# A change to a kernel

A Trainium2 kernel in raw Bass. Each change is traced through the code before it is run; then its result is given, and at the end why.

## The inputs

The reference program's inputs, by name, type and shape:

~~~text
L0_attn_x: float32 [2, 4096, 256]
L0_attn_time_mix_k: float32 [256]
L0_attn_time_mix_v: float32 [256]
L0_attn_time_mix_r: float32 [256]
L0_attn_W_k: float32 [256, 256]
L0_attn_W_v: float32 [256, 256]
L0_attn_W_r: float32 [256, 256]
L0_attn_W_o: float32 [256, 256]
L0_attn_time_decay: float32 [256]
L0_attn_time_first: float32 [256]
L0_ffn_w1_w: float32 [1024, 256]
L0_ffn_w1_s: float32 [1024]
L0_ffn_w2_w: float32 [1024, 256]
L0_ffn_w2_s: float32 [1024]
L0_ffn_h1_w: float32 [1024, 1024]
L0_ffn_h1_s: float32 [1024]
L0_ffn_h2_w: float32 [1024, 1024]
L0_ffn_h2_s: float32 [1024]
L0_ffn_w3_w: float32 [256, 1024]
L0_ffn_w3_s: float32 [256]
~~~

## The kernel

This version passes the check below. Parts that the changes do not touch are left out, as marked.

~~~python
import itertools
from contextlib import ExitStack
import numpy as np
from concourse import mybir
F32 = mybir.dt.float32
F32R = mybir.dt.float32r
BF16 = mybir.dt.bfloat16
U16 = mybir.dt.uint16
I32 = mybir.dt.int32
ALU = mybir.AluOpType
ACT = mybir.ActivationFunctionType
AX_X = mybir.AxisListType.X
P = 128
# ... lines 14 to 23 left out
class Tally:
    def __init__(self, ctx, nc, name, per, unit=1, ahead=1, like=None):
        self.sem = like.sem if like else ctx.enter_context(nc.semaphore(name))
# ... lines 27 to 29 left out
    def at(self, tile, k=None):
        k = self.per if k is None else k
        return tile * (self.per * self.unit) + (self.ahead * self.per + k) * self.unit
# ... lines 33 to 35 left out
class Chain:
    def __init__(self, ctx, nc, name, per=0):
        self.sem = ctx.enter_context(nc.semaphore(name))
        self.per, self.n = per, 0
    def link(self, instruction):
        instruction.then_inc(self.sem, 1)
        self.n += 1
# ... lines 43 to 48 left out
    def __init__(self, ctx, nc, chunks, seqs, halves, seg, banks, tok, dve_chain, pool_chain, ahead, seqs_ahead, like=None):
        n_seqs, blocks = len(seqs), len(seqs) * halves
        self.seqs = slice(seqs[0], seqs[-1] + 1)
        self.pairs = seqs
        self.blocks = range(seqs[0] * halves, (seqs[-1] + 1) * halves)
        self.cols = slice(seqs[0] * seg, (seqs[-1] + 1) * seg)
        self.banks, self.tok = banks, tok
# ... lines 56 to 61 left out
        self.pe_kvr = by_chunk("pe_kvr", 3 * chunks, like and like.pe_kvr)
        self.pe_wo = by_seq("pe_wo", n_seqs, like and like.pe_wo)
        self.pe_x2T = by_chunk("pe_x2T", chunks, like and like.pe_x2T)
        self.act_x = by_chunk("act_x", 2 + chunks, like and like.act_x)
        self.act_kvr = by_chunk("act_kvr", 3 * chunks, like and like.act_kvr)
        self.act_exp = by_chunk("act_exp", 5, like and like.act_exp)
        self.act_x2 = by_chunk("act_x2", chunks, like and like.act_x2)
        self.act_seed = by_seq("act_seed", n_seqs, like and like.act_seed)
        self.act_x1 = by_seq("act_x1", n_seqs, like and like.act_x1)
        self.act_norm1 = by_seq("act_norm1", blocks, like and like.act_norm1)
        self.act_norm2 = by_seq("act_norm2", blocks, like and like.act_norm2)
        self.dve_mix = by_chunk("dve_mix", 3 * chunks, like and like.dve_mix)
# ... lines 74 to 79 left out
def build(nc, x, vectors, w_mix, w_ffn, s3, out):
    n_seq, T, D = x.shape
    DC = D // P
    H = 1024
    HC = H // P
    TILE = 512
    SEG = TILE // n_seq
    HALVES = SEG // P
    NB = TILE // P
    NT = T // SEG
# ... lines 90 to 92 left out
    HALF = Q // 2
    QC = HC // 2
    STEPS, SLOTS = 7, 7
    HALF_STEPS = 2 * 2 * STEPS
# ... lines 97 to 100 left out
    out_tiles = out.rearrange("n (i h p) d -> n i p h d", h=HALVES, p=P)
    with ExitStack() as ctx:
        def sb(name, shape, dt=F32):
            return ctx.enter_context(nc.sbuf_tensor(name, shape, dt))
        def overlay(name, shape, dt):
            with nc.sbuf_tensor(name, shape, dt) as t:
# ... lines 107 to 112 left out
        DONE = (2, 4, 6, 17, 23)
# ... lines 114 to 119 left out
        seq = sb("seq", [P, DC, n_seq, SEG + 1])
# ... lines 121 to 127 left out
        v_sb = sb("v_sb", [P, DC, TILE])
        x1_next = sb("x1_next", [P, NB, D])
# ... lines 130 to 140 left out
        s3_row = sb("s3_row", [P, D])
        ident = sb("ident", [P, P])
        carry_x = sb("carry_x", [P, DC, n_seq, 1])
        carry_p = sb("carry_p", [P, DC, n_seq, 1])
# ... lines 145 to 160 left out
        acc0, acc1, acc2 = (ctx.enter_context(nc.psum_tensor(f"acc{i}", [P, 1024], F32)) for i in range(3))
        att = ctx.enter_context(nc.psum_tensor("att", [P, 1024], F32))
        BANK = [t[:, 512 * h:512 * (h + 1)] for t in (acc0, acc1, acc2, att) for h in range(2)]
        PAIRS = [(BANK[a], BANK[a + 1]) for a in (0, 4, 6, 2, 0, 4, 2, 4)]
        REUSE = {4: 1, 5: 2, 6: 4, 7: 6}
        KVR_BANK = [2, 3, 0, 1, 2, 3]
        X = [acc0, acc2]
        Y = [acc2, acc0]
        Z = acc1
        B11, T1, B21, B22, T2, T3, T4, B12 = range(8)
# ... lines 171 to 177 stand in the diff
        PLAIN_BANKS = [((acc2, att), (acc0, acc1)), ((acc2, acc0), (acc2, acc0))]
        GATE_BANKS = [[BANK[b] for b in order] for order in ((4, 5, 6, 7, 2, 3, 1, 6), (0, 1, 4, 5, 2, 3, 4, 5))]
# ... lines 180 to 185 stand in the diff
        def flat(slot):
            return slot.rearrange("p c o -> p (c o)").bitcast(F32)
        scratch = nc.dram_tensor("scratch", [2, STEPS + 1, 2, P, HALF], F32, kind="Internal").ap()
        w_plain = nc.dram_tensor("w_plain", [P, W3], F32, kind="Internal").ap()
        tmk, tmv, tmr, decay, first = (vec[:, DC * j:DC * (j + 1)] for j in range(5))
        s1, s2, sh1, sh2 = (vec[:, 5 * DC + HC * j:5 * DC + HC * (j + 1)] for j in range(4))
        norm_ch = norm[:].rearrange("p (c t) -> p c t", c=DC)
        out_tok = mix_v[:].rearrange("p c t -> p (c t)").rearrange("p (b d) -> p b d", b=NB)
# ... lines 194 to 197 left out
        now, before = seq[:, :, :, 1:], seq[:, :, :, 0:SEG]
# ... lines 199 to 205 left out
        ld_const = ctx.enter_context(nc.semaphore("ld_const"))
        ld_first = [ctx.enter_context(nc.semaphore(f"ld_first{n}")) for n in range(n_seq)]
        ld_w, through_w3, ld_s3 = (ctx.enter_context(nc.semaphore(n)) for n in ("ld_w", "through_w3", "ld_s3"))
        ld_raw = [[ctx.enter_context(nc.semaphore(f"ld_raw{l + 1}_{k}")) for k in range(4)] for l in range(2)]
        ld_eighth = [ctx.enter_context(nc.semaphore(f"ld_eighth{l + 1}")) for l in range(2)]
        sums = [ctx.enter_context(nc.semaphore(f"sums{l + 1}")) for l in range(2)]
        st_block = [[ctx.enter_context(nc.semaphore(f"st_block{l + 1}_{k}")) for k in range(4)] for l in range(2)]
        st_sum = [[ctx.enter_context(nc.semaphore(f"st_sum{l + 1}_{k}")) for k in range(4)] for l in range(2)]
        setup_pool = ctx.enter_context(nc.semaphore("setup_pool"))
        setup_dve = ctx.enter_context(nc.semaphore("setup_dve"))
        setup_ident = ctx.enter_context(nc.semaphore("setup_ident"))
        spare = ctx.enter_context(nc.semaphore("spare"))
        flag_sum = ctx.enter_context(nc.semaphore("flag_sum"))
        flag_set = ctx.enter_context(nc.semaphore("flag_set"))
        low_done = ctx.enter_context(nc.semaphore("low_done"))
        ld_stage = ctx.enter_context(nc.semaphore("ld_stage"))
# ... lines 222 to 230 left out
        FIRST = [Mixing(ctx, nc, DC, range(1), HALVES, SEG, FIRST_BANKS[0], by_block(norm_first), *first_chains, ahead=0, seqs_ahead=0)]
        FIRST.append(Mixing(ctx, nc, DC, range(1, 2), HALVES, SEG, FIRST_BANKS[1], by_block(norm_first), *first_chains, ahead=1, seqs_ahead=1,
                            like=FIRST[0]))
        WHOLE = Mixing(ctx, nc, DC, range(n_seq), HALVES, SEG, [BANK[b] for b in (6, 7, 6, 7)], by_block(norm[:]),
                       Chain(ctx, nc, "dve_chain", 40), Chain(ctx, nc, "pool_chain", 28), ahead=1, seqs_ahead=0, like=FIRST[0])
        pe_a, pe_b, pe_half, pe_w3 = (tally(n, k) for n, k in (("pe_a", HC), ("pe_b", HC), ("pe_half", HALF_STEPS), ("pe_w3", 2)))
# ... lines 237 to 242 left out
        act_g11, act_g12, act_g22, act_g21 = (tally(n, 2 * QC) for n in ("act_g11", "act_g12", "act_g22", "act_g21"))
# ... lines 244 to 246 left out
        dve_loB11, dve_loT1, dve_loT23, dve_loB22, dve_loB21, dve_loT4 = (tally(f"dve_lo{n}", 1) for n in (
            "B11", "T1", "T23", "B22", "B21", "T4"))
        act_hiG11, act_hiG12, act_hiG22, act_hiG21 = (tally(f"act_hiG{n}", 1) for n in (11, 12, 22, 21))
        dve_loG11, dve_loG12, dve_loG22, dve_loG21 = (tally(f"dve_loG{n}", 1) for n in (11, 12, 22, 21))
        dve_fin = tally("dve_fin", 2)
        dve_seed, pool_rstd = tally("dve_seed", 2), tally("pool_rstd", 2)
        ld_ring = [tally(f"ld_ring{k}", USES, 16) for k in range(SLOTS)]
        ld_x = tally("ld_x", n_seq, 16)
# ... lines 255 to 261 stand in the diff
        first_y = ctx.enter_context(nc.semaphore("first_y"))
        first_moments = ctx.enter_context(nc.semaphore("first_moments"))
        first_seed = ctx.enter_context(nc.semaphore("first_seed"))
        first_rstd = ctx.enter_context(nc.semaphore("first_rstd"))
# ... lines 266 to 271 left out
        def _(sp):
# ... lines 273 to 281 left out
            def keep_x1(t, parts=None):
                sp.wait_ge(WHOLE.act_x1.sem, WHOLE.act_x1.at(t))
                stand_alone(sp, spare, t)
                for n in range(n_seq):
                    st_x1.add(sp.dma_start(out_tiles[n, t], x1_next[:, HALVES * n:HALVES * (n + 1), :]))
            def stored(i):
                sp.wait_ge(st_out.sem, st_out.at(i))
# ... lines 289 to 297 stand in the diff
                    src = AREA[block][:, HALF * (n % 2):HALF * (n % 2 + 1)]
                    sp.wait_ge(ld_raw[0][block], 16)
                else:
                    src = scratch[1, PLAIN_WEIGHTS[n // 2], n % 2]
                    sp.wait_ge(st_block[1][n // 2], 16)
                if n < SLOTS:
# ... lines 304 to 313 stand in the diff
                    if l == 0:
                        load_plain(1, n)
                    else:
                        sp.sem_inc(ld_ring[n].sem, (USES - 2) * 16)
                        load_ring(n)
            def to_scratch(l, step, src, stored):
                sp.dma_start(scratch[l, step].rearrange("h p f -> p h f"), src.rearrange("p (h f) -> p h f", h=2)).then_inc(stored, 16)
# ... lines 321 to 331 left out
            def store_sum(l, k):
                step, src = ((S1, S1_), (S3, S3_), (S2, S2_), (S4, S4_))[k]
                sp.wait_ge(sums[l], k + 1)
                to_scratch(l, step, src, st_sum[l][k])
            for n in range(n_seq):
                sp.dma_start(x_in[:, HALVES * n:HALVES * (n + 1), :], x_tiles[n, 0]).then_inc(ld_first[n], 16)
# ... lines 338 to 356 left out
            sp.dma_start(s3_row[:], s3.broadcast_to([P, D])).then_inc(ld_s3, 16)
            for n in range(n_seq):
                sp.wait_ge(ld_first[n], 16)
            sp.sem_inc(ld_x.sem, 2 * 16 * n_seq)
            load_x(1)
            keep_blocks(1, range(4))
            store_sum(0, 0)
# ... lines 364 to 379 stand in the diff
            sp.wait_ge(low_done, DONE[3] + 2)
            sp.wait_ge(st_sum[0][3], 16)
            load_area(1, A12_)
            for k in range(4):
                store_sum(1, k)
            load_x(2)
            refill_plain(1, range(SLOTS))
            keep_x1(1)
            stored(0)
            with sp.Fori(1, NT - 2) as i:
                refill(i)
# ... lines 391 to 403 stand in the diff
                t.start(pe)
            def keep_warm(n, moving, bank=BANK[3]):
                bank = bank[:, 0:moving.free_size()]
                for _ in range(n):
                    pe.matmul(bank, ident[:], moving, start=True, stop=True)
            def transposed(s, bank, b, c):
                return pe.transpose(bank[:, b * P:(b + 1) * P], s.tok[:, b, c * P:(c + 1) * P], ident[:])
# ... lines 411 to 416 left out
            def project(s, t, chunks=range(3 * DC)):
                for j in chunks:
                    which, e = divmod(j, DC)
                    src = (mix_k, mix_v, mix_r)[which]
                    pe.wait_ge(s.dve_mix.sem, s.dve_mix.at(t, (which + 1) * DC))
                    if s is WHOLE and j >= 2:
                        pe.wait_ge(s.act_kvr.sem, s.act_kvr.at(t, j - 1))
                    elif j >= 4:
                        pe.wait_ge(s.act_kvr.sem, s.act_kvr.at(t, j - 3))
                    for c in range(DC):
                        mm = pe.matmul(s.banks[KVR_BANK[j]][:, s.cols], wm[:, which, c, e * P:(e + 1) * P], src[:, c, s.cols],
                                       start=(c == 0), stop=(c == DC - 1))
                    s.pe_kvr.add(mm)
            def project_out(s, t):
                pe.wait_ge(s.act_seed.sem, s.act_seed.at(t))
                if s is not WHOLE:
                    for c in range(DC):
                        if c == 0:
                            pe.wait_ge(first_y, 1 + FIRST.index(s))
# ... lines 436 to 451 left out
            def transpose_x2(s, t):
                pe.wait_ge(s.act_x1.sem, s.act_x1.at(t))
# ... lines 454 to 466 left out
            def mlp(exact, part):
# ... lines 468 to 470 left out
                def gate(i, chunks=range(HC)):
                    pe.wait_ge(WHOLE.dve_x2.sem, WHOLE.dve_x2.at(i))
                    for m, j in itertools.product(chunks, range(2)):
# ... lines 474 to 481 left out
                        w, done, bank = (w1, w2)[j], (pe_a, pe_b)[j], PAIRS[m][j]
                        for c in range(DC):
                            pe.matmul(bank[:], w[:, c, m * P:(m + 1) * P], act(x2_hi[:, c, :]), start=(c == 0), stop=False)
# ... lines 485 to 491 stand in the diff
                        n = 2 * STEPS * l + 2 * s + h
                        pe.wait_ge(ld_ring[n % SLOTS].sem, ld_ring[n % SLOTS].at(i, n // SLOTS + 1))
                        if l == 0 and k == T4:
                            pe.wait_ge(dve_lo6.sem, dve_lo6.at(i))
                        elif l == 0:
                            rest = {B11: dve_lo01, T1: dve_lo01, B21: dve_lo23, B22: dve_lo23, T2: dve_lo45, T3: dve_lo45}[k]
# ... lines 498 to 511 left out
                def free(i, l, k):
                    if l == 0 and k in (B11, T1):
                        pe.wait_ge(dve_prod.sem, dve_prod.at(i, {B11: 5, T1: 7}[k]))
                    if l == 1 and k == B11:
                        pe.wait_ge(act_g11.sem, act_g11.at(i, QC))
                    if l == 1 and k == T1:
                        pe.wait_ge(dve_c12.sem, dve_c12.at(i, 1))
                    if k in (B21, T2):
                        pe.wait_ge(act_p1.sem, act_p1.at(i, l + 1))
                    if k == B22:
                        pe.wait_ge(act_p5.sem, act_p5.at(i, l + 1))
                    if k == T3:
# ... lines 524 to 531 stand in the diff
                                  skip_group_check=True)
                        mm = pe.matmul(bank, act(op_lo[:, k, c, at:at + P]), w3[:, chunks + c, :], start=False,
                                       stop=(chunks > 0 and c == QC - 1), skip_group_check=True)
                    return mm
                def last(i, between=None):
                    pe.wait_ge(dve_c12.sem, dve_c12.at(i))
                    pe.wait_ge(dve_loG12.sem, dve_loG12.at(i))
                    accumulate(2, T1, 0, True)
                    accumulate(3, T1, 0, False)
                    pe.wait_ge(dve_loG22.sem, dve_loG22.at(i))
# ... lines 542 to 551 stand in the diff
                def sum_flags(k):
                    pe.wait_ge(low_done, DONE[k])
# ... lines 554 to 559 stand in the diff
                    accumulate(1, B11, 0, False)
                    pe.wait_ge(dve_loG21.sem, dve_loG21.at(0))
                    accumulate(0, B21, QC, False)
                    pe_w3.add(accumulate(1, B21, QC, False))
                    transpose_x2(WHOLE, 1)
# ... lines 565 to 571 stand in the diff
                def gate_first(n, chunks=range(HC)):
                    s = FIRST[n]
                    pe.wait_ge(s.dve_x2.sem, s.dve_x2.at(0))
                    for m in chunks:
                        bank = GATE_BANKS[n][m]
                        if n == 0 and m == 0:
                            pe.wait_ge(ld_w, 16 * 2)
                        if n == 0 and m in (4, 5):
                            pe.wait_ge(FIRST[1].act_kvr.sem, FIRST[1].act_kvr.at(0, m + 1))
# ... lines 581 to 594 left out
                def plain(l, s, block, halves=(0, 1)):
                    k, bank = PLAIN_OPERANDS[block % 2][s], PLAIN_BANKS[l][s][block // 2]
# ... lines 597 to 646 left out
                if part == 2:
# ... lines 648 to 654 left out
                    transpose_x(WHOLE, 1)
                    plain(0, 1, 0, [1])
                    plain(0, 1, 1)
# ... lines 658 to 666 stand in the diff
                        plain(1, 0, block)
                    plain(1, 1, 0)
                    plain(1, 1, 1)
# ... lines 670 to 675 left out
                pe.sem_inc(pe_half.sem, HALF_STEPS - PLAIN_STEPS)
# ... lines 677 to 712 left out
            early_seq, late_seq = FIRST
# ... lines 714 to 719 left out
            pe.wait_ge(early_seq.act_kvr.sem, early_seq.act_kvr.at(0))
# ... lines 721 to 723 left out
            pe.wait_ge(early_seq.act_x1.sem, early_seq.act_x1.at(0))
            pe.wait_ge(setup_dve, 1)
            pe.wait_ge(low_done, DONE[0])
# ... lines 727 to 764 left out
        def _(act):
# ... lines 766 to 771 left out
            def ln1(s, t):
                if s is WHOLE:
                    act.wait_ge(pool_rstd.sem, pool_rstd.at(t - 1, 1))
                else:
                    act.wait_ge(*((first_moments, 1), (first_rstd, 1))[FIRST.index(s)])
                normalise(s, x_in, s.act_norm1)
            def ln2(s, t):
# ... lines 779 to 782 left out
                else:
                    act.wait_ge(first_moments, 2 + FIRST.index(s))
                act.wait_ge(s.act_x1.sem, s.act_x1.at(t))
                normalise(s, x1_next, s.act_norm2)
            def copy_x(s, t):
                if s is WHOLE:
                    act.wait_ge(s.pool_num.sem, s.pool_num.at(t - 1))
                    act.wait_ge(s.act_x.sem, s.act_x.at(t - 1))
                s.act_x.add(act.activation(seq[:, :, s.seqs, 0:1], carry_x[:, :, s.seqs], ACT.Copy))
                for c in range(DC):
                    act.wait_ge(s.pe_xT.sem, s.pe_xT.at(t, c + 1))
                    s.act_x.add(act.activation(now[:, c, s.seqs], s.banks[c][:].rearrange("p (n t) -> p n t", n=n_seq)[:, s.seqs], ACT.Copy))
                act.wait_ge(s.act_x.sem, s.act_x.at(t, 3))
                s.act_x.add(act.activation(carry_x[:, :, s.seqs], seq[:, :, s.seqs, SEG:SEG + 1], ACT.Copy))
            def copy_kvr(s, t, chunks=range(3 * DC)):
# ... lines 798 to 803 stand in the diff
                ap, sign = ((fresh, -1.0), (norm_ch, 1.0), (mix_v, 1.0), (mix_k, -1.0))[k]
                s.act_exp.add(act.activation(ap[:, :, s.cols], ap[:, :, s.cols], ACT.Exp, scale=sign))
            def exp_r(s, t):
                act.wait_ge(s.act_kvr.sem, s.act_kvr.at(t))
                s.act_exp.add(act.activation(r_sb[:, :, s.cols], r_sb[:, :, s.cols], ACT.Exp, scale=-1.0))
            def seed_x(s, t):
                act.wait_ge(s.act_kvr.sem, s.act_kvr.at(t))
# ... lines 811 to 819 left out
            def copy_x1(s, t):
                if s is WHOLE:
                    act.wait_ge(st_x1.sem, st_x1.at(t - 1))
                if s is not WHOLE:
                    first_bank, second_bank = WO_BANKS[FIRST.index(s)]
                    act.wait_ge(first_wo, 1 + FIRST.index(s))
                    act.activation(x1_next[:, s.blocks[0], :], first_bank[:, s.cols], ACT.Copy).then_inc(first_x1, 1)
# ... lines 827 to 848 left out
            def hi23(i, g):
                act.wait_ge(dve_prod.sem, dve_prod.at(i, QC + 2 * g + 2))
                hi(slice(B21, B22 + 1), PAIR_OF[g], act_hi23)
            def hi45(i, g):
                act.wait_ge(dve_t23.sem, dve_t23.at(i, g + 1))
                hi(slice(T2, T3 + 1), PAIR_OF[g], act_hi45)
            def hi6(i):
# ... lines 856 to 862 stand in the diff
                if l == 0:
                    act.wait_ge(dve_prod.sem, dve_prod.at(i))
# ... lines 865 to 867 left out
            def p5(i, l):
                part(i, l, T1, Z, C22, act_p5)
# ... lines 870 to 873 left out
            def g12(i, l):
                act.wait_ge(dve_c12.sem, dve_c12.at(i, l + 1))
                for c in range(QC):
                    gelu(l, B12, parts[:, C12, c, :], c, c, act_g12)
            def g22(i, l):
                act.wait_ge(dve_c22.sem, dve_c22.at(i, l + 1))
# ... lines 880 to 886 stand in the diff
                act.wait_ge(pe_half.sem, pe_half.at(i, 2 * STEPS * (l + 1)))
                for c in range(QC):
                    gelu(l, B21, X[l][:, c * SEG:(c + 1) * SEG], c, QC + c, act_g21)
            def hiB11(i):
                act.wait_ge(act_g11.sem, act_g11.at(i, QC))
                hi(B11, ALL, act_hiB11)
# ... lines 893 to 907 left out
            def hiG12(i):
                act.wait_ge(act_g12.sem, act_g12.at(i))
# ... lines 910 to 928 left out
            def gelu_plain(l, row, s):
                done = ((act_g11, act_g12), (act_g21, act_g22))[row][s]
                src, block = PLAIN_BANKS[l][s][row], PLAIN_OPERANDS[row][s]
                if s == 0:
                    act.wait_ge(first_rows.sem, first_rows.at(0, 2 * l + row + 1))
                else:
                    act.wait_ge(pe_half.sem, pe_half.at(0, 8 * l + 4 * row + 4))
                for c in range(QC):
                    gelu(l, block, src[:, c * SEG:(c + 1) * SEG], c, row * QC + c, done)
            checked = [0]
# ... lines 939 to 950 left out
            def check_half(n):
                sem, value = (ld_ring[n].sem, ld_ring[n].at(0, 2)) if n < SLOTS else (ld_eighth[1], 16)
                check_piece(CHECK_AT[3] + n, flat(PLAIN_SLOTS[1][n]), sem, value)
            def check_w3():
                check_piece(CHECK_AT[3] + 8, w_raw[:, W3_AT:W3_AT + W3], through_w3, 16 * 2)
            def check_sum(l, k):
                check_piece(CHECK_AT[4] + 4 * l + k, (S1_, S3_, S2_, S4_)[k], sums[l], k + 1)
            early_seq, late_seq = FIRST
            act.activation(warm_act[:], zeros[:], ACT.Exp)
            ln1(early_seq, 0)
# ... lines 961 to 970 stand in the diff
            copy_x(late_seq, 0)
            seed_x(early_seq, 0)
            check_gate(0)
            check_gate(1)
            assert checked[0] == DONE[0]
# ... lines 976 to 1024 left out
            copy_x(WHOLE, 1)
            check_sum(0, 1)
            check_half(7)
# ... lines 1028 to 1054 stand in the diff
            gelu_plain(1, 1, 1)
            round_x2(WHOLE, 1)
            for t in (act_hi45, act_hi6, act_p1, act_p5, act_u2, act_hiT23, act_hiT4, act_hiB11, act_hiT1, act_hiB21, act_hiB22,
                      act_hiG11, act_hiG12, act_hiG21, act_hiG22):
                act.sem_inc(t.sem, t.per)
            with act.Fori(1, NT - 1) as i:
# ... lines 1061 to 1157 left out
        def _(dve):
# ... lines 1159 to 1162 left out
            def link(s, instruction):
                s.dve_chain.link(instruction)
            def settle(s, t):
                s.dve_chain.wait(dve, t)
# ... lines 1167 to 1183 left out
            def newton_steps(s, blocks):
# ... lines 1185 to 1193 left out
                dve.scalar_tensor_tensor(offset[:, b], moments[:, b, 0], -1.0, y, ALU.mult, ALU.mult).then_inc(first_moments, 1)
# ... lines 1195 to 1200 left out
            def mix_difference(s, t):
                dve.wait_ge(s.act_x.sem, s.act_x.at(t, 1 + DC))
# ... lines 1203 to 1214 left out
            def running_max(s, t, c):
                if s is not WHOLE:
                    dve.wait_ge(s.act_kvr.sem, s.act_kvr.at(t, c + 1))
                if c == 0:
                    if s is WHOLE:
                        dve.wait_ge(s.act_kvr.sem, s.act_kvr.at(t, DC))
                    dve.wait_ge(s.dve_mix.sem, s.dve_mix.at(t))
                    link(s, dve.tensor_copy(seq[:, :, s.seqs, 0:1], carry_p[:, :, s.seqs]))
                    settle(s, t)
                for n in s.pairs:
                    link(s, dve.tensor_tensor_scan(
                        now[:, c, n, :], decay[:, c:c + 1].broadcast_to([P, SEG]), by_seq(k_sb[:])[:, c, n, :],
                        carry_p[:, c, n, :], ALU.add, ALU.max))
# ... lines 1228 to 1233 stand in the diff
                for c in range(DC):
                    link(s, dve.scalar_tensor_tensor(by_seq(mix_k[:])[:, c, s.seqs], k4[:, c], first[:, c:c + 1], p4[:, c], ALU.add, ALU.subtract))
            def next_exponents(s, t):
                k4, p4 = by_seq(k_sb[:])[:, :, s.seqs], before[:, :, s.seqs]
                for c in range(DC):
                    link(s, dve.scalar_tensor_tensor(by_seq(norm_ch)[:, c, s.seqs], p4[:, c], decay[:, c:c + 1], k4[:, c], ALU.add, ALU.subtract))
# ... lines 1240 to 1243 left out
            def now_clamps(s, t, k):
                e = mix_k[:, :, s.cols]
                dve.wait_ge(s.pe_kvr.sem, s.pe_kvr.at(t, 2 * DC))
                s.dve_pre.add(dve.tensor_scalar(mix_v[:, :, s.cols], e, 0.0, -CLAMP, ALU.min, ALU.max))
                dve.wait_ge(s.dve_pre.sem, s.dve_pre.at(t, k + 1))
                s.dve_pre.add(dve.tensor_scalar(e, e, 0.0, CLAMP, ALU.max, ALU.min))
            def next_clamps(s, t, k):
                g = norm_ch[:, :, s.cols]
                if s is WHOLE:
                    dve.wait_ge(dve_prod.sem, dve_prod.at(t - 1))
                s.dve_pre.add(dve.tensor_scalar(fresh[:, :, s.cols], g, 0.0, CLAMP, ALU.max, ALU.min))
                dve.wait_ge(s.dve_pre.sem, s.dve_pre.at(t, k + 1))
                s.dve_pre.add(dve.tensor_scalar(g, g, 0.0, -CLAMP, ALU.min, ALU.max))
# ... lines 1257 to 1259 left out
            def first_exponents(s, t):
                next_exponents(s, t)
                settle(s, t)
                next_clamps(s, t, 0)
                now_exponents(s, t)
                settle(s, t)
# ... lines 1266 to 1271 stand in the diff
                if c == 0:
                    settle(s, t)
                    link(s, dve.tensor_copy(seq[:, :, s.seqs, 0:1], carry_q[:, :, s.seqs]))
                for n in s.pairs:
                    link(s, dve.tensor_tensor_scan(
                        now[:, c, n, :], by_seq(norm_ch)[:, c, n, :], by_seq(fresh[:])[:, c, n, :],
# ... lines 1278 to 1281 left out
            def denominator(s, t):
                dve.wait_ge(s.act_exp.sem, s.act_exp.at(t, 5 if s is FIRST[1] else 4))
# ... lines 1284 to 1294 left out
            def weigh_first(s, c):
                if c == 0:
                    dve.wait_ge(first_num, 1 + FIRST.index(s))
# ... lines 1298 to 1309 left out
            def ln2_statistics(s, t):
                if s is not WHOLE:
                    dve.wait_ge(first_x1, 1 + FIRST.index(s))
                    settle(s, t)
                    link(s, dve.bn_stats(stats[:, s.blocks[0], :], x1_next[:, s.blocks[0], :]))
                    dve.wait_ge(s.act_x1.sem, s.act_x1.at(t))
# ... lines 1316 to 1320 left out
                dve.wait_ge(s.act_x1.sem, s.act_x1.at(t))
# ... lines 1322 to 1351 left out
            def lo_plain(k, done, n):
                dve.wait_ge(pool_hi.sem, pool_hi.at(0, n))
                lo(k, ALL, done)
# ... lines 1355 to 1374 left out
            def lo23(i, g):
                dve.wait_ge(act_hi23.sem, act_hi23.at(i, g + 1))
                lo(slice(B21, B22 + 1), PAIR_OF[g], dve_lo23)
            def lo45(i, g):
                dve.wait_ge(act_hi45.sem, act_hi45.at(i, g + 1))
                lo(slice(T2, T3 + 1), PAIR_OF[g], dve_lo45)
            def lo6(i):
# ... lines 1382 to 1388 stand in the diff
                dve_c12.add(dve.tensor_tensor(parts[:, C12, :, :], by_chunk(Z), parts[:, C12, :, :], ALU.add))
            def c22(i, l):
                after(i, l, T3)
                dve.wait_ge(act_p5.sem, act_p5.at(i, l + 1))
                dve_c22.add(dve.tensor_tensor(parts[:, C22, :, :], by_chunk(X[l]), parts[:, C22, :, :], ALU.add))
            def t1b(i):
                dve.wait_ge(act_g11.sem, act_g11.at(i, QC))
                dve.wait_ge(act_g12.sem, act_g12.at(i, QC))
# ... lines 1397 to 1435 left out
            def finish(i, k, j):
                dve.wait_ge(pe_w3.sem, pe_w3.at(i, k))
                dve_fin.add(dve.tensor_tensor(out_tok[:, 2 * j:2 * j + 2, :], Z[:, 2 * D * j:2 * D * (j + 1)].rearrange("p (b d) -> p b d", b=2),
                                              s3_row[:].rearrange("p (a d) -> p a d", a=1).broadcast_to([P, 2, D]), ALU.mult))
            def combine(l, k, dst, a, b, op):
                if k:
                    dve.wait_ge(sums[l], k)
                dve.tensor_tensor(dst, a, b, op).then_inc(sums[l], 1)
            def block_sum(l, k):
                for block in ((A21_, A22_), (A11_,), (), (A12_,))[k]:
                    dve.wait_ge(ld_raw[l][block], 16)
                if l == 0:
                    over, kept = ((A22_, 3), (A21_, None), (A11_, 0), (A12_, 1))[k]
                    if kept is not None:
                        dve.wait_ge(st_block[0][kept], 16)
                    for n in (2 * FIRST_BLOCKS.index(over), 2 * FIRST_BLOCKS.index(over) + 1):
                        if n < SLOTS:
                            dve.wait_ge(ld_ring[n].sem, ld_ring[n].at(0, 1))
                        else:
                            dve.wait_ge(ld_eighth[0], 16)
                a21, a22, a11, a12 = AREA
                dst, a, b, op = ((S1_, a21, a22, ALU.add), (S3_, a11, a21, ALU.subtract), (S2_, S1_, a11, ALU.subtract), (S4_, a12, S2_, ALU.subtract))[k]
                combine(l, k, dst, a, b, op)
            def set_flag(k):
                dve.wait_ge(flag_sum, k + 1)
# ... lines 1461 to 1474 stand in the diff
            ln1_statistics(early_seq, 0)
            reciprocal_deviation(early_seq, 0, early_seq.blocks)
# ... lines 1477 to 1479 left out
            dve.wait_ge(ld_const, 16 * 2)
            dve.wait_ge(setup_pool, 2)
# ... lines 1482 to 1489 stand in the diff
                recurrence(early_seq, 0, c)
            denominator(early_seq, 0)
            gated_denominator(early_seq, 0)
            invert(early_seq, 0)
            for c in range(DC):
                weigh_first(early_seq, c)
# ... lines 1496 to 1550 left out
            block_sum(0, 2)
            mix(WHOLE, 1, 1)
            mix(WHOLE, 1, 2)
            block_sum(0, 3)
            running_max(WHOLE, 1, 0)
# ... lines 1556 to 1573 stand in the diff
            block_sum(1, 3)
            lo_plain(B21, dve_loG21, 6)
            ln2_statistics(WHOLE, 1)
            seed(WHOLE, 1, WHOLE.blocks, dve_seed.add)
# ... lines 1578 to 1587 stand in the diff
                dve.wait_ge(st_sum[1][k], 16)
            for t in (dve_t1, dve_t23, dve_t4, dve_lo45, dve_lo6, dve_c12, dve_c22, dve_t1b, dve_t23b, dve_t4b, dve_loT23, dve_loT4):
                dve.sem_inc(t.sem, t.per)
            with dve.Fori(1, NT - 1) as i:
# ... lines 1592 to 1685 left out
            c22(i, 1)
            loT4(i)
            loG12(i)
# ... lines 1689 to 1696 stand in the diff
            def settle(s, t):
                s.pool_chain.wait(pool, t)
            def newton_steps(s, t, blocks, finished):
                b = slice(blocks[0], blocks[-1] + 1)
                h, y, u = half_var[:, b], rstd[:, b], newton[:, b]
                s.pool_chain.link(pool.tensor_tensor(mean_neg[:, b], zeros[:, b], moments[:, b, 0], ALU.subtract))
# ... lines 1703 to 1715 left out
            def numerator(s, t):
                if s is not FIRST[1]:
                    pool.wait_ge(s.dve_den.sem, s.dve_den.at(t))
                pool.wait_ge(s.act_exp.sem, s.act_exp.at(t, 5 if s is FIRST[1] else 4))
# ... lines 1720 to 1730 left out
            def hi_plain(l, row, s):
                ready = ((act_g11, act_g12), (act_g21, act_g22))[row][s]
                k = PLAIN_OPERANDS[row][s]
                pool.wait_ge(ready.sem, ready.at(0, (l + 1) * QC))
                if s == 0:
                    pool.wait_ge(first_rows.sem, first_rows.at(0, 2 * l + 2))
                else:
                    pool.wait_ge(pe_half.sem, pe_half.at(0, 8 * l + (6, 8)[row]))
                pool_hi.add(pool.tensor_copy(op_hi[:, k, :, :], blocks8[:, k, :, :]))
# ... lines 1740 to 1754 left out
            pool.memset(carry_p[:], LOWEST).then_inc(setup_pool, 1)
            pool.wait_ge(setup_pool, 2)
            pool.wait_ge(first_seed, 1)
            newton_steps(FIRST[1], 0, FIRST[1].blocks, lambda instruction: instruction.then_inc(first_rstd, 1))
            for s in FIRST:
                numerator(s, 0)
            pool.sem_inc(WHOLE.pool_chain.sem, WHOLE.pool_chain.per)
            tile_newton(1, 1)
# ... lines 1763 to 1770 stand in the diff
            hi_plain(1, 1, 1)
            add_out(0, (0, 1))
            pool.sem_inc(pool_rstd.sem, 1)
            pool.sem_inc(WHOLE.pool_chain.sem, WHOLE.pool_chain.per - WHOLE.pool_chain.n)
            WHOLE.pool_chain.n = 0
            with pool.Fori(1, NT - 1) as i:
# ... lines 1777 to 1811 left out
~~~

## The check

Each version is built for the chip and then run in the instruction-level simulator with its race detector on. The run must end, and the outputs must be finite and agree with the reference within bounds. A version can fail by a data race, a semaphore race, a deadlock, NaN or inf, wrong values, a read of memory that it has not written, or a refusal by the build. The simulator fills memory that was never written with NaN and refuses most reads of bytes that still belong to an earlier tile.

## Change 1, to the kernel above

~~~diff
--- before.py
+++ after.py
@@ -171,7 +171,11 @@
         OPERANDS = [(B11, T1, B21, T2, B22, T3, T4), (B11, T1, T2, B22, T3, B21, T4)]
         A11, S1, A12, S2, S4, S3, A22, A21 = range(STEPS + 1)
         WEIGHTS = [(A11, S1, A12, S2, S4, S3, A22), (A11, S1, S2, S4, S3, A12, A22)]
+        LAST_OPERANDS = [(B11, T1, T2, B21, T3, B22, T4), OPERANDS[1]]
+        LAST_WEIGHTS = [(A11, S1, S2, A12, S3, S4, A22), WEIGHTS[1]]
         C12, C22 = 0, 1
+        def operands(t):
+            return LAST_OPERANDS if isinstance(t, int) and t == NT - 1 else OPERANDS
         PLAIN_STEPS = 2 * 2 * 4
         PLAIN_WEIGHTS = (A11, A12, A21, A22)
         PLAIN_OPERANDS = ((B11, T1), (B21, B22))
@@ -180,6 +184,7 @@
         FIRST_BANKS = ([BANK[b] for b in (6, 7, 4, 5)], BANK[0:4])
         WO_BANKS = [[BANK[b] for b in pair] for pair in ((6, 7), (3, 1))]
         FLAG_BANK = [BANK[b] for b in (7, 0, 0, 4, 4)]
+        LAST_BLOCK = BANK[6][:, 0:D]
         PAIR_OF, ALL = (slice(0, 2), slice(2, 4)), slice(0, QC)
         eighth = [t[:, T4, :, :].rearrange("p c t -> p (c t)").rearrange("p (c o) -> p c o", c=2) for t in (op_hi, op_lo)]
         PLAIN_SLOTS = [[ring[:, k, :, :] for k in range(SLOTS)] + [eighth[l]] for l in range(2)]
@@ -255,7 +260,8 @@
         st_out = tally("st_out", n_seq, 16, ahead=0)
         sp_stored = tally("sp_stored", 1)
         st_x1 = tally("st_x1", n_seq, 16)
-        dve_last, st_last = (ctx.enter_context(nc.semaphore(n)) for n in ("dve_last", "st_last"))
+        dve_last, st_last, pe_block = (ctx.enter_context(nc.semaphore(n)) for n in ("dve_last", "st_last", "pe_block"))
+        first_scan = ctx.enter_context(nc.semaphore("first_scan"))
         first_wo = ctx.enter_context(nc.semaphore("first_wo"))
         first_x1 = ctx.enter_context(nc.semaphore("first_x1"))
         first_num = ctx.enter_context(nc.semaphore("first_num"))
@@ -289,9 +295,9 @@
                 sp.sem_inc(sp_stored.sem, 1)
             def fill(n, src):
                 ld_ring[n % SLOTS].add(sp.dma_start(ring[:, n % SLOTS, :, :].rearrange("p c o -> p (c o)").bitcast(F32), src))
-            def load_ring(n):
+            def load_ring(n, weights=WEIGHTS):
                 l, s, h = n // (2 * STEPS), n // 2 % STEPS, n % 2
-                fill(n, scratch[l, WEIGHTS[l][s], h])
+                fill(n, scratch[l, weights[l][s], h])
             def load_plain(l, n):
                 if l == 0:
                     block = FIRST_BLOCKS[n // 2]
@@ -304,10 +310,10 @@
                     fill(n, src)
                 else:
                     sp.dma_start(flat(eighth[l]), src).then_inc(ld_eighth[l], 16)
-            def refill(i, last=False):
+            def refill(i, last=False, following=WEIGHTS):
                 for n in range(HALF_STEPS - SLOTS if last else HALF_STEPS):
                     sp.wait_ge(pe_half.sem, pe_half.at(i, n + 1))
-                    load_ring((n + SLOTS) % HALF_STEPS)
+                    load_ring((n + SLOTS) % HALF_STEPS, LAST_WEIGHTS if last else following if n + SLOTS >= HALF_STEPS else WEIGHTS)
             def refill_plain(l, steps):
                 for n in steps:
                     sp.wait_ge(pe_half.sem, pe_half.at(0, 8 * l + n + 1))
@@ -364,16 +370,15 @@
             keep_x1(0)
             store_sum(0, 1)
             load_plain(1, SLOTS)
-            refill_plain(0, range(4))
-            store_sum(0, 2)
-            refill_plain(0, range(4, 5))
-            store_sum(0, 3)
-            refill_plain(0, range(5, SLOTS))
+            refill_plain(0, range(SLOTS))
             sp.wait_ge(low_done, 9)
+            sp.wait_ge(sums[0], 3)
             sp.wait_ge(st_sum[0][0], 16)
             load_area(1, A22_)
             sp.wait_ge(st_sum[0][1], 16)
             load_area(1, A21_)
+            store_sum(0, 2)
+            store_sum(0, 3)
             sp.wait_ge(low_done, DONE[3] + 1)
             sp.wait_ge(st_sum[0][2], 16)
             load_area(1, A11_)
@@ -391,13 +396,15 @@
                 load_x(i + 2)
                 keep_x1(i + 1)
                 stored(i)
-            refill(NT - 2)
+            refill(NT - 2, following=LAST_WEIGHTS)
             stored(NT - 2)
             refill(NT - 1, last=True)
-            for k, j in enumerate((1, 0)):
-                sp.wait_ge(dve_last, 2 * k + 2)
-                sp.dma_start(out_tiles[j, NT - 1], out_tok[:, HALVES * j:HALVES * (j + 1), :]).then_inc(st_last, 16)
-            sp.wait_ge(st_last, 16 * n_seq)
+            sp.wait_ge(dve_last, 2)
+            sp.dma_start(out_tiles[1, NT - 1], out_tok[:, HALVES:2 * HALVES, :]).then_inc(st_last, 16)
+            for b in range(HALVES):
+                sp.wait_ge(dve_last, 2 * b + 4)
+                sp.dma_start(out_tiles[0, NT - 1][:, b, :], out_tok[:, b, :]).then_inc(st_last, 16)
+            sp.wait_ge(st_last, 16 * (1 + HALVES))
         @block.tensor
         def _(pe):
             for t in (pe_a, pe_b, pe_half, pe_w3):
@@ -485,7 +492,7 @@
                             mm = pe.matmul(bank[:], w[:, c, m * P:(m + 1) * P], act(x2_lo[:, c, :]), start=False, stop=(c == DC - 1))
                         done.add(mm)
                 def step(i, l, s, halves=(0, 1)):
-                    k = OPERANDS[l][s]
+                    k = operands(i)[l][s]
                     begins = k in (B11, T1)
                     bank = {B11: X[l], T1: Z, B21: Y[l], T2: X[l], B22: Z, T3: X[l], T4: X[l]}[k]
                     for h in halves:
@@ -524,8 +531,8 @@
                         pe.wait_ge(act_u2.sem, act_u2.at(i, l + 1))
                     if k == T4:
                         pe.wait_ge(dve_c22.sem, dve_c22.at(i, l + 1))
-                def accumulate(b, k, chunks, start):
-                    bank = Z[:, b * D:(b + 1) * D]
+                def accumulate(b, k, chunks, start, bank=None):
+                    bank = Z[:, b * D:(b + 1) * D] if bank is None else bank
                     for c in range(QC):
                         at = (b % 2) * P
                         pe.matmul(bank, act(op_hi[:, k, c, at:at + P]), w3[:, chunks + c, :], start=(start and c == 0), stop=False,
@@ -542,10 +549,16 @@
                     accumulate(2, B22, QC, False)
                     pe_w3.add(accumulate(3, B22, QC, False))
                     pe.wait_ge(dve_loG11.sem, dve_loG11.at(i))
+                    if between is None:
+                        accumulate(0, B11, 0, True, LAST_BLOCK)
+                        accumulate(1, B11, 0, True)
+                        pe.wait_ge(dve_loG21.sem, dve_loG21.at(i))
+                        accumulate(0, B21, QC, False, LAST_BLOCK).then_inc(pe_block, 1)
+                        accumulate(1, B21, QC, False).then_inc(pe_block, 1)
+                        return
                     accumulate(0, B11, 0, True)
                     accumulate(1, B11, 0, False)
-                    if between:
-                        between()
+                    between()
                     pe.wait_ge(dve_loG21.sem, dve_loG21.at(i))
                     accumulate(0, B21, QC, False)
                     pe_w3.add(accumulate(1, B21, QC, False))
@@ -554,6 +567,8 @@
                     pe.matmul(FLAG_BANK[k][0:1, 0:CHECKS[k]], ones[:], low_sums[:, CHECK_AT[k]:CHECK_AT[k] + CHECKS[k]],
                               start=True, stop=True).then_inc(flag_sum, 1)
                 def first_last():
+                    pe.wait_ge(act_g12.sem, act_g12.at(0, 2 * QC))
+                    sum_flags(4)
                     pe.wait_ge(act_g22.sem, act_g22.at(0, QC))
                     pe.wait_ge(dve_loG11.sem, dve_loG11.at(0))
                     accumulate(0, B11, 0, True)
@@ -565,7 +580,6 @@
                     pe.wait_ge(dve_loG12.sem, dve_loG12.at(0))
                     accumulate(2, T1, 0, True)
                     accumulate(3, T1, 0, False)
-                    sum_flags(4)
                     pe.wait_ge(dve_loG22.sem, dve_loG22.at(0))
                     accumulate(2, B22, QC, False)
                     pe_w3.add(accumulate(3, B22, QC, False))
@@ -658,9 +672,9 @@
                     project(WHOLE, 1, [0, 1])
                     plain(0, 1, 2)
                     plain(0, 1, 3)
-                    project(WHOLE, 1, [2, 3, 4])
+                    project(WHOLE, 1, [2, 3])
                     sum_flags(3)
-                    project(WHOLE, 1, [5])
+                    project(WHOLE, 1, [4, 5])
                     return
                 if part == 3:
                     for block in range(4):
@@ -798,6 +812,8 @@
                 for j in chunks:
                     which, e = divmod(j, DC)
                     act.wait_ge(s.pe_kvr.sem, s.pe_kvr.at(t, j + 1))
+                    if s is FIRST[0] and which == 0:
+                        act.wait_ge(first_scan, e + 1)
                     s.act_kvr.add(act.activation((k_sb, v_sb, r_sb)[which][:, e, s.cols], s.banks[KVR_BANK[j]][:, s.cols], ACT.Copy))
             def exp(s, t, k):
                 act.wait_ge(s.dve_pre.sem, s.dve_pre.at(t, (1, 2, 3, 4)[k] if isinstance(t, int) and t < 2 else (3, 4, 1, 2)[k]))
@@ -856,7 +872,7 @@
                 act.wait_ge(dve_t4.sem, dve_t4.at(i))
                 hi(T4, ALL, act_hi6)
             def part(i, l, k, src, dst, done):
-                act.wait_ge(pe_half.sem, pe_half.at(i, 2 * STEPS * l + 2 * (OPERANDS[l].index(k) + 1)))
+                act.wait_ge(pe_half.sem, pe_half.at(i, 2 * STEPS * l + 2 * (operands(i)[l].index(k) + 1)))
                 done.add(act.activation(parts[:, dst, :, :], src[:].rearrange("p (m t) -> p m t", m=QC), ACT.Copy))
             def p1(i, l):
                 act.wait_ge(pe_half.sem, pe_half.at(i, 2 * STEPS * l + 2))
@@ -880,7 +896,7 @@
                 for c in range(QC):
                     gelu(l, B22, parts[:, C22, c, :], c, QC + c, act_g22)
             def g11(i, l):
-                act.wait_ge(pe_half.sem, pe_half.at(i, 2 * STEPS * l + 2 * (OPERANDS[l].index(B21) + 1)))
+                act.wait_ge(pe_half.sem, pe_half.at(i, 2 * STEPS * l + 2 * (operands(i)[l].index(B21) + 1)))
                 for c in range(QC):
                     gelu(l, B11, Y[l][:, c * SEG:(c + 1) * SEG], c, c, act_g11)
             def g21(i, l):
@@ -961,10 +977,9 @@
             copy_x(early_seq, 0)
             copy_kvr(early_seq, 0, [0, 1])
             ln1(late_seq, 0)
-            copy_kvr(early_seq, 0, [2, 3])
             exp(early_seq, 0, 0)
             exp(early_seq, 0, 1)
-            copy_kvr(early_seq, 0, [4, 5])
+            copy_kvr(early_seq, 0, range(2, 3 * DC))
             exp(early_seq, 0, 2)
             exp(early_seq, 0, 3)
             exp_r(early_seq, 0)
@@ -1028,27 +1043,26 @@
             check_half(0)
             gelu_plain(0, 0, 1)
             copy_kvr(WHOLE, 1, [0, 1])
-            for n in range(1, 6):
+            for n in range(1, SLOTS):
                 check_half(n)
+            assert checked[0] == DONE[3]
             copy_kvr(WHOLE, 1, [2])
-            check_half(6)
-            assert checked[0] == DONE[3]
+            gelu_plain(0, 1, 1)
             copy_kvr(WHOLE, 1, [3])
             for k in range(4):
                 exp(WHOLE, 1, k)
             copy_kvr(WHOLE, 1, [4, 5])
             exp_r(WHOLE, 1)
             seed_x(WHOLE, 1)
-            gelu_plain(0, 1, 1)
-            gelu_plain(1, 0, 0)
             check_sum(0, 2)
             check_sum(0, 3)
+            gelu_plain(1, 0, 0)
             check_sum(1, 0)
             gelu_plain(1, 1, 0)
             check_sum(1, 1)
-            check_sum(1, 2)
             gelu_plain(1, 0, 1)
             copy_x1(WHOLE, 1)
+            check_sum(1, 2)
             check_sum(1, 3)
             assert checked[0] == DONE[4]
             ln2(WHOLE, 1)
@@ -1228,6 +1242,20 @@
                 if c == DC - 1:
                     settle(s, t)
                     link(s, dve.tensor_copy(carry_p[:, :, s.seqs], seq[:, :, s.seqs, SEG:SEG + 1]))
+            def first_running_max(s):
+                dve.wait_ge(s.dve_mix.sem, s.dve_mix.at(0))
+                dve.wait_ge(s.act_x.sem, s.act_x.at(0))
+                link(s, dve.tensor_copy(seq[:, :, s.seqs, 0:1], carry_p[:, :, s.seqs]))
+                settle(s, 0)
+                n = s.pairs[0]
+                for c in range(DC):
+                    dve.wait_ge(s.pe_kvr.sem, s.pe_kvr.at(0, c + 1))
+                    dve.tensor_tensor_scan(
+                        now[:, c, n, :], decay[:, c:c + 1].broadcast_to([P, SEG]), s.banks[KVR_BANK[c]][:, s.cols],
+                        carry_p[:, c, n, :], ALU.add, ALU.max).then_inc(first_scan, 1)
+                dve.wait_ge(first_scan, DC)
+                link(s, dve.tensor_copy(carry_p[:, :, s.seqs], seq[:, :, s.seqs, SEG:SEG + 1]))
+                dve.wait_ge(s.act_kvr.sem, s.act_kvr.at(0, DC))
             def now_exponents(s, t):
                 k4, p4 = by_seq(k_sb[:])[:, :, s.seqs], before[:, :, s.seqs]
                 dve.wait_ge(s.pe_kvr.sem, s.pe_kvr.at(t, DC))
@@ -1266,6 +1294,8 @@
                 now_clamps(s, t, 2)
             def gain(s, t):
                 dve.wait_ge(s.act_exp.sem, s.act_exp.at(t, 2))
+                if s is FIRST[0]:
+                    dve.wait_ge(s.act_kvr.sem, s.act_kvr.at(t, 2 * DC))
                 new = fresh[:, :, s.cols]
                 link(s, dve.tensor_tensor(new, new, v_sb[:, :, s.cols], ALU.mult))
             def recurrence(s, t, c):
@@ -1382,7 +1412,7 @@
                 dve.wait_ge(act_hi6.sem, act_hi6.at(i))
                 lo(T4, ALL, dve_lo6)
             def after(i, l, k):
-                dve.wait_ge(pe_half.sem, pe_half.at(i, 2 * STEPS * l + 2 * (OPERANDS[l].index(k) + 1)))
+                dve.wait_ge(pe_half.sem, pe_half.at(i, 2 * STEPS * l + 2 * (operands(i)[l].index(k) + 1)))
             def c12(i, l):
                 after(i, l, B22)
                 dve.wait_ge(act_u2.sem, act_u2.at(i, l + 1))
@@ -1461,14 +1491,19 @@
                 dve.tensor_reduce(low_max[:, k:k + 1], FLAG_BANK[k][0:1, 0:CHECKS[k]], AX_X, ALU.max).then_inc(flag_set, 1)
                 dve.wait_ge(flag_set, 2 * k + 1)
                 dve.tensor_scalar(general[:, k:k + 1], low_max[:, k:k + 1], 1.0, None, ALU.min).then_inc(flag_set, 1)
-            def finish_last(k, j):
-                tok = out_tok[:, 2 * j:2 * j + 2, :]
-                dve.wait_ge(pe_w3.sem, pe_w3.at(NT - 1, k))
-                dve.tensor_tensor(tok, Z[:, 2 * D * j:2 * D * (j + 1)].rearrange("p (b d) -> p b d", b=2),
+            def finish_last():
+                dve.wait_ge(WHOLE.act_x1.sem, WHOLE.act_x1.at(NT - 1))
+                pair = out_tok[:, 2:4, :]
+                dve.wait_ge(pe_w3.sem, pe_w3.at(NT - 1, 1))
+                dve.tensor_tensor(pair, Z[:, 2 * D:4 * D].rearrange("p (b d) -> p b d", b=2),
                                   s3_row[:].rearrange("p (a d) -> p a d", a=1).broadcast_to([P, 2, D]), ALU.mult).then_inc(dve_last, 1)
-                dve.wait_ge(dve_last, 2 * k - 1)
-                dve.wait_ge(WHOLE.act_x1.sem, WHOLE.act_x1.at(NT - 1))
-                dve.tensor_tensor(tok, tok, x1_next[:, 2 * j:2 * j + 2, :], ALU.add).then_inc(dve_last, 1)
+                dve.wait_ge(dve_last, 1)
+                dve.tensor_tensor(pair, pair, x1_next[:, 2:4, :], ALU.add).then_inc(dve_last, 1)
+                for b, bank in enumerate((LAST_BLOCK, Z[:, D:2 * D])):
+                    dve.wait_ge(pe_block, b + 1)
+                    dve.tensor_tensor(out_tok[:, b, :], bank, s3_row[:], ALU.mult).then_inc(dve_last, 1)
+                    dve.wait_ge(dve_last, 2 * b + 3)
+                    dve.tensor_tensor(out_tok[:, b, :], out_tok[:, b, :], x1_next[:, b, :], ALU.add).then_inc(dve_last, 1)
             dve.memset(ones[:], 1.0).then_inc(setup_dve, 1)
             early_seq, late_seq = FIRST
             dve.wait_ge(ld_first[0], 16)
@@ -1482,8 +1517,7 @@
             mix_difference(early_seq, 0)
             for which in range(3):
                 mix(early_seq, 0, which)
-            for c in range(DC):
-                running_max(early_seq, 0, c)
+            first_running_max(early_seq)
             first_exponents(early_seq, 0)
             gain(early_seq, 0)
             for c in range(DC):
@@ -1556,18 +1590,23 @@
             running_max(WHOLE, 1, 1)
             lo_plain(B11, dve_loB11, 1)
             lo_plain(B21, dve_loB21, 2)
-            first_exponents(WHOLE, 1)
+            next_exponents(WHOLE, 1)
+            settle(WHOLE, 1)
+            next_clamps(WHOLE, 1, 0)
             set_flag(3)
+            now_exponents(WHOLE, 1)
+            settle(WHOLE, 1)
+            now_clamps(WHOLE, 1, 2)
             lo_plain(T1, dve_loT1, 3)
-            block_sum(1, 0)
             gain(WHOLE, 1)
             recurrence(WHOLE, 1, 0)
             recurrence(WHOLE, 1, 1)
+            lo_plain(B22, dve_loB22, 4)
+            block_sum(1, 0)
             denominator(WHOLE, 1)
             gated_denominator(WHOLE, 1)
             invert(WHOLE, 1)
             weigh(WHOLE, 1)
-            lo_plain(B22, dve_loB22, 4)
             block_sum(1, 1)
             lo_plain(B11, dve_loG11, 5)
             block_sum(1, 2)
@@ -1578,10 +1617,10 @@
             dve.wait_ge(dve_seed.sem, dve_seed.at(0, 2))
             newton_steps(FIRST[0], WHOLE.blocks)
             lo_plain(T1, dve_loG12, 7)
+            set_flag(4)
             lo_plain(B22, dve_loG22, 8)
             finish(0, 1, 0)
             rest_x2(WHOLE, 1)
-            set_flag(4)
             finish(0, 2, 1)
             WHOLE.dve_chain.end_tile()
             for k in range(4):
@@ -1689,8 +1728,7 @@
             loG22(i)
             loG11(i)
             loG21(i)
-            finish_last(1, 1)
-            finish_last(2, 0)
+            finish_last()
         @block.gpsimd
         def _(pool):
             pool_rstd.start(pool)
@@ -1763,8 +1801,8 @@
             hi_plain(0, 0, 0)
             hi_plain(0, 1, 0)
             hi_plain(0, 0, 1)
+            hi_plain(0, 1, 1)
             numerator(WHOLE, 1)
-            hi_plain(0, 1, 1)
             hi_plain(1, 0, 0)
             hi_plain(1, 1, 0)
             hi_plain(1, 0, 1)
~~~

### Trace

1. The hunks in diff order.
   - LAST_OPERANDS, LAST_WEIGHTS and `operands(t)`: a step order for tile NT-1.
   - LAST_BLOCK = BANK[6][:, 0:D]: first bank of `att`.
   - Semaphores `pe_block`, `first_scan`.
   - sp: `load_ring`/`refill` take weights; `store_sum(0, 2)` and `store_sum(0, 3)` move behind `load_area(1, A22_)` and `load_area(1, A21_)`; the final stores are split.
   - pe: `step` uses `operands(i)`; `accumulate` gets a bank; `last` a tail branch; `sum_flags(4)` moves to the head of `first_last`; `sum_flags(3)` moves before chunk 4.
   - act: `copy_kvr` waits on `first_scan`; `exp` moves before chunks 2 to 5; checks and gelus reorder.
   - dve: `first_running_max` reads PSUM; `gain` waits; `finish_last` is rewritten; `set_flag(3)`, `set_flag(4)`, `lo_plain(B22, dve_loB22, 4)`, `block_sum(1, 0)` move.
   - pool: `numerator(WHOLE, 1)` goes behind `hi_plain(0, 1, 1)`.

2. Last-tile order. Old l=0: B11,T1,B21,T2,B22,T3,T4 with A11,S1,A12,S2,S4,S3,A22. New: B11,T1,T2,B21,T3,B22,T4 with A11,S1,S2,A12,S3,S4,A22. Each operand keeps its weight: T2-S2, B21-A12, T3-S3, B22-S4. Pairing holds.

3. Ring contents. `refill` at tile i waits for n and loads index (n+7)%28. For n=21..27 the index is 0..6, steps 0 to 3 of the next tile, h up to step 3 half 0. With `following=LAST_WEIGHTS` in `refill(NT - 2, ...)` those are A11,A11,S1,S1,S2,S2,A12. In `refill(NT-1, last=True)` n=0..20 loads 7..27 with LAST_WEIGHTS, beginning with A12's second half. Inside Fori `following` is WEIGHTS, and i runs 1..NT-3, so tiles 2..NT-2 get WEIGHTS. `operands(i)` sees a loop register inside the loop, hence OPERANDS. The pe and act loops print `Fori(1, NT - 1)`, so the tile NT-1 tail is Python code with an int. Consistent.

4. Banks in the new order. X[0]=acc0, Y[0]=acc2, Z=acc1. Old: X gets B11, T2, T3, T4; Y gets B21; Z gets T1, B22. If B11 goes to X, T2 continues X after p1 copied it, T3 continues X. `free` for B21 and T2 waits `act_p1`, set after step 0. T3 waits act_u2 or p5 in partly hidden lines. Does u2 depend on B21? U2 is X after T2 by algebra (P1+P6); `part` computes its wait by `index(k)`, so T2 resolves to step 2, before T3 in the new order. B22 waits `act_p5`, whose `part(i, l, T1, Z, C22, act_p5)` waits step 1. T3 then waits `act_u2`. No cycle: u2 needs only T2, step 2.

5. c12 waits `after(i, l, B22)` and c22 waits `after(i, l, T3)`. T4 waits `dve_c22`, at step 6. c22 reads X after T3 (step 4), before T4; fine. A question is dve order: c12 (B22, step 5) ahead of c22 (T3, step 4) on the queue only delays. g11 reads Y, waits B21 at step 3; Y holds B11+B21. Act queue order between p5, u2, g11 is hidden, but each waits on steps of pe that need at most p1, p5, u2. If g11 precedes u2 on act, g11 needs B21 at step 3, which needs only p1; u2 then lets T3 run. If u2 precedes g11, no loop. Operand readiness dve_lo23 and dve_lo45 is waited for by k, and all come before the steps from DVE work that precedes c12. T2 at step 2 needs `dve_lo45`, and that comes from `act_hi45`, itself after dve_t23; these need no step of this tile beyond those shown.

6. `last` tail. LAST_BLOCK is att bank 6; the tail writes (0,B11) into bank 6 with start, (1,B11) into Z[:, D:2D] with start=True. D: act_x count and DC=2 (KVR_BANK has 3*DC=6) give D=256, so bank 6's slice is 1 KiB and Z[0:512] is acc1's first bank. The start clears the bits of that whole bank; block 0 is not in it now, and blocks 2,3 lie at Z 512..1023, another bank. Who last used att bank 6 in tile NT-1? Gate pairs and WHOLE.banks, transposes for NT-1; act_x1 for NT-1 reads there earlier. mlp gate products of NT-1 use PAIRS[1]=(4,5), (6,7); dve_prod follows long before. Projections of tile NT do not exist. Z's first bank: l=1 g21 reads X[1]; B22 in Z read by c12, waited by dve_c12. In the old code accumulate(0) wrote the same bank with the same waits.

7. DVE reads of LAST_BLOCK after `pe_block` 1 while pe writes bank 2 (acc1 first bank): different banks, no collision. `dve_last` counts: pair mult 1, add 2; b=0: 3, wait 3, add 4; b=1: 5, wait 5, add 6. sp waits 2, 4, 6: matches. Stores: 3 increments of 16; HALVES = 2 (SEG 256), total 16*3 = 48. `pe_w3.at(NT-1, 1)`: one add in the tail; enough. out_tok is mix_v; earlier tile stores waited by `stored(NT-2)` on sp are not a DVE wait here, but the old finish_last had the same writes and other waits gate them.

8. `first_scan`. Scan reads PSUM bank KVR_BANK[c] = 2, 3 of early banks (6,7,4,5): BANK[4], BANK[5], columns of seq 0; one PSUM tensor input, SBUF others: legal. Act's copy of chunk e waits first_scan e+1, so no collision. `act_kvr`: chunk 2 uses KVR 0 (BANK 6), others different. pe chunk 4 reuses bank 2 after `act_kvr` at j-3. `now_exponents` reads k_sb and `first_running_max` waits act_kvr DC. seq column 0 copy waits settle. `now` is overwritten after dve_mix completes; pool readers of seq? act's carry_x copy is act_x at 0 full, waited. Previous version's wait on `act_kvr` implied act_x; the added wait covers it.

9. Chain counts: `first_chains` per-tile totals. The two scans and their `link` for FIRST[0] are gone (two links fewer), the two copies kept. `Chain.wait` uses n; the per for first chains is hidden but FIRST passes no per for loops presumably. `settle` before `first_exponents`' reading of `before`: next_exponents reads seq written by scans, waited by `first_scan`; column 0 copy settled. next_exponents reads k_sb, waited. The carry_p copy is linked, settled later; it reads seq, and recurrence rewrites seq after settle.

10. Act order for early: `exp(early, 0)` now precedes chunks 2 to 5. exp 0 waits dve_pre 1, after next_clamps; DVE's path needs pe_kvr DC and act_kvr DC only, through now_clamps, which waits `pe_kvr.at(t, 2*DC)`. exp 1 needs dve_pre 2, in next_clamps (k=0), before now_clamps. Good. pe chunks 2, 3 need no act (j>=4 waits act_kvr j-3 = 1, 2). pe reaches 2*DC=4 free. No cycle. `norm_ch` as next target: norm read by `mix`, done. mix_v clamp waits pe_kvr 4. gain now waits act_kvr 2*DC: v_sb.

11. Flag 3. pe `sum_flags(3)` after project [2,3] waits low_done 17; act does check_half up to 6 after copy_kvr [0,1] and before copy_kvr [2]. Project chunk 3 waits act_kvr.at(3-1=2): copies 0,1: done. FLAG_BANK[3] = BANK[4]. WHOLE.banks = (6,7,6,7); bank 4 belongs to acc2. Plain(0,1,·) uses PLAIN_BANKS[0][1] = (acc0, acc1); (0,0) uses (acc2, att): acc2 = banks 4, 5 read by gelu_plain(0,0,0) earlier. Chunk 4 waits act_kvr 3, copy 2. gelu_plain(0,1,1) waits pe_half 8, from plain(0,1,3), issued earlier. DVE `set_flag(3)` sits after next_clamps(WHOLE), before now_exponents; act's exps follow. next_clamps needs k copies 0, 1 only, plus dve_prod. set_flag(3) needs pe past chunks 2, 3: act_kvr 2. Good. But plain(1,0) writes PLAIN_BANKS[1][0]=(acc2, acc0) after flag read: hidden wait region, yet pe issues part 3 after sum_flags; bank 4 rewritten by plain(1,0,0) needs flag_set or implied order. plain(1,0) blocks need dve_lo operands such as dve_loB11, dve_loB21, both before set_flag(3); dve_loT1 and dve_loB22 after it.

12. plain(1,0) means s=0: operands B11, B21, whose lo is `lo_plain(B11, dve_loB11, 1)` and B21, both issued before `set_flag(3)` in old and new. Old order: first_exponents then set_flag(3); pe then project(5), part 3 after project_out? `project_out(WHOLE,1)`'s place relative to part 3 is not printed; the hidden plain lines may hold a wait. The old code's exposure is the same kind: set_flag's read against plain(1,0,0). New chunks 4, 5 after the flag wait act_kvr.at(1, 4), copies 0-3, and copy 4 comes behind exps. Chunk 5 waits act_kvr 4 = copy 3, which does not involve DVE's `set_flag(3)`. Chunks 4, 5 give slack only. In the old order chunk 5 also waited copy 3.

13. Flag 4: sum_flags(4) at the head of first_last, FLAG_BANK 4 = BANK[4], acc2, waits `act_g12.at(0, 2*QC)`, the gelu of row 0, s=1 of l=1, reading PLAIN_BANKS[1][1][0] = acc2. That closes the bank against ACT reads. low_done 23 needs check_sum(1,3), on act after copy_x1(WHOLE,1). copy_x1 needs project_out, whose seed is on act earlier; pe issues it before first_last if transpose_x2 inside first_last is to work. check_sum(1,3) needs sums[1] 4 from DVE `block_sum(1, 3)`, which waits ld_raw[1] areas, sp loads.

14. sp cycle check. New sp: refill_plain(0, range(7)) waits pe_half 1..7; low_done 9 covers act's sum checks up to there; `sums[0]` 3; then load A22, A21 waits st_sum 0, 1; store_sum(0,2), (0,3); low_done 18 for `load_area(1, A11_)`. DONE[3]+1 = 18 is check_sum(0,2), +2 = 19 check_sum(0,3). These overwrite S areas. Act reaches check_sum(0,2) after gelu_plain(0,1,1) and seed_x: exps need DVE up to now_clamps, which does not need `block_sum(1,0)`. Before, block_sum(1,0) preceded gain; now later. block_sum(0,3) waits st_block and ld_ring uses for l=0 only. Loading A22 overwrites an area: readers S1 = A21+A22 (sums 1) and the store; overlays of S1_ on others are hidden, and S2 = S1-a11 is sums 3, hence the added wait. A21 is read by S3 = a11-a21 (sums 2). S4 = a12-S2 reads S2_ only. Loading A21 into its area if S3_ overlays it is guarded by st_sum 1 and low_done 9.

15. DVE `lo_plain(B22, dve_loB22, 4)` now precedes denominator. It needs pool_hi 4 = the fourth hi_plain, (0,1,1), moved before numerator(WHOLE,1). numerator waits dve_den, which follows lo_plain B22. Pool: hi_plain(0,1,1) needs act_g22, act gelu_plain(0,1,1), moved ahead of the exps, and pe_half 8. No cycle: gelu waits only pe. lo_plain T1 (3) needs pool_hi 3, earlier. Denominator waits act_exp 4, from exps of act, needing now_clamps, already issued.

16. set_flag(4) now precedes lo_plain(B22, dve_loG22, 8), after lo_plain(T1, dve_loG12, 7). pe's sum_flags(4) is at the head of first_last and waits act g12 and low_done 23; before it pe needs part 3 operands (loT1, loB22 earlier). lo 5 (loG11) precedes block_sum(1,2), fine. lo 6 loG21 needs pool_hi(1,1,0), act earlier. lo 7 needs hi_plain(1,0,1), act gelu_plain(1,0,1). Flag bank 4 then next written by pe gate of WHOLE after rest_x2, behind set_flag. gelu_plain(1,1,1) reads acc0. No collision.

17. Weighing: every traced wait has a producer that does not depend on it, counts match, banks are separated. The riskiest access is the direct PSUM scan read, closed by `act.wait_ge(first_scan, e + 1)`. The residue is hidden overlays and the bank 4 flag read against plain(1,0,0). The forecast is a pass, with a race as the remaining risk.

Verdict before the run: it passes the check (chance of passing: 66 in 100).

### Result

The version passed the check. It also gave the right result on a Trainium2 chip.

## Why change 1 passed

A near version failed with a data race:

~~~text
RaceCondition: Single-core race (core 0)
READ(v_sb) without proper synchronization with prior op WRITE(v_sb) which is Activation instruction #14, but this READ is only synchronized with Activation instructions through #13.
Prior Instruction I-13001 : ACT Activation wait:S[pe_kvr]>=3 out=[dt.float32@v_sb_set:[[1024, 128], [1, 256]]] in=[dt.float32@att_set:[[1024, 128], [1, 256]], 0, 1, 0] func=ActivationFunctionType.Copy  update:S[act_kvr]++1
[cut]
~~~

From that version to this one:

~~~diff
--- before.py
+++ after.py
@@ -373,4 +373,5 @@
             refill_plain(0, range(SLOTS))
             sp.wait_ge(low_done, 9)
+            sp.wait_ge(sums[0], 3)
             sp.wait_ge(st_sum[0][0], 16)
             load_area(1, A22_)
@@ -1294,4 +1295,6 @@
             def gain(s, t):
                 dve.wait_ge(s.act_exp.sem, s.act_exp.at(t, 2))
+                if s is FIRST[0]:
+                    dve.wait_ge(s.act_kvr.sem, s.act_kvr.at(t, 2 * DC))
                 new = fresh[:, :, s.cols]
                 link(s, dve.tensor_tensor(new, new, v_sb[:, :, s.cols], ALU.mult))
~~~

The change is most easily broken where `gain` for `FIRST[0]` reads `v_sb`. In the old ScalarE order `copy_kvr(early_seq, 0, [2, 3])`, which writes `v_sb`, came before `exp(early_seq, 0, 0)`. So `dve.wait_ge(s.act_exp.sem, s.act_exp.at(t, 2))` also covered both value copies. The change issues exp 0 and exp 1 first and only then `copy_kvr(early_seq, 0, range(2, 3 * DC))`. The exp wait then says nothing about the value copies.

The line that restores the order is `dve.wait_ge(s.act_kvr.sem, s.act_kvr.at(t, 2 * DC))`. With `DC` 2 and `ahead=0` it waits for 4, that is copies 0 to 3, of which 2 and 3 are the value chunks.

The near version lacked it. The message names the pair: a READ of `v_sb` against the `Copy` that waits for `pe_kvr` at 3, reads `att` and increments `act_kvr`. That is chunk 2. The reader was synchronized only through Activation #13, one before that write; that the reader is the multiply in `gain` is likely, since the message does not print it.

`WHOLE` at tile 1 needs no such line, because its copies 2 and 3 are issued before its exps. The rule is from the message: a read must be synchronized with the prior write. The version also gave the right result on the chip.

The trace in hindsight. Step 10 decided it: it saw the exps move ahead of the value copies and ended "gain now waits act_kvr 2*DC: v_sb". It never said that `act_exp` 2 had lost its cover.

Step 17 is false on "The riskiest access is the direct PSUM scan read"; the near version's run failed at `v_sb`.

Step 10, "through now_clamps, which waits": exps 0 and 1 need `dve_pre` 1 and 2, both added in `next_clamps`, before `now_clamps`.

Step 12, "chunks 4, 5 after the flag wait act_kvr.at(1, 4)": chunk 4 waits for 3, chunk 5 for 4.

Step 4, "in partly hidden lines": the `T3` wait on `act_u2` is printed.

Step 3, "The pe and act loops print `Fori(1, NT - 1)`": the act, dve and pool loops are printed so, but the pe loop stands in left-out lines.

Steps 4, 5, 9 and 12 leaned on left-out lines, step 9 also on "presumably". The pass settles step 12's bank 4 doubt for that simulator run.

To carry over. When ScalarE instructions are reordered, check every reader whose wait on a later instruction also covered an earlier write: here moving exps 0 and 1 ahead of the `v_sb` copies meant `gain` needed its own wait on `act_kvr`.
